# A change to a kernel

A Trainium2 kernel in Tile. Each change is traced through the code before it is run; then its result is given, and at the end why.

## The inputs

From the reference program:

~~~python
kernel_name = 'mk_cond_resid_d4_seqx_r4_9d0153'
~~~

The reference program's inputs, by name, type and shape:

~~~text
x: float32 [32, 64, 1024]
itok_B_78_3631: int32 [32]
itok_B_0_15: int32 [32]
itok_B_1_14: int32 [32]
itok_B_2_6: int32 [32]
L0_cond_log_dt: float32 [64]
L0_cond_C: float32 [64, 64, 2]
L0_cond_log_A_real: float32 [64, 64]
L0_cond_A_imag: float32 [64, 64]
L0_cond_D: float32 [64]
L1_cond_weight: float32 [16, 1024, 1024]
L2_cond_weight: float32 [16, 1024, 1024]
L3_cond_W_gate: float32 [2752, 1024]
L3_cond_W_up: float32 [2752, 1024]
L3_cond_W_down: float32 [1024, 2752]
L3_cond_A_gate: float32 [1, 16, 16, 1024]
L3_cond_B_gate: float32 [1, 16, 2752, 16]
L3_cond_A_up: float32 [1, 16, 16, 1024]
L3_cond_B_up: float32 [1, 16, 2752, 16]
L3_cond_A_down: float32 [1, 16, 16, 2752]
L3_cond_B_down: float32 [1, 16, 1024, 16]
~~~

## The kernel

This version passes the check below. Parts that the changes do not touch are left out, as marked.

~~~python
import math
from contextlib import ExitStack
import concourse.bass as bass
import concourse.tile as tile
from concourse import mybir
from concourse._compat import with_exitstack
F32 = mybir.dt.float32
F32R = mybir.dt.float32r
I32 = mybir.dt.int32
AF = mybir.ActivationFunctionType
ALU = mybir.AluOpType
SP = mybir.EngineType.SP
P = 128
B, H, L = 32, 64, 1024
NS = 64
KT = L // P
F = 2752
FT = F // P
TAIL = F - FT * P
R = 16
NE = 16
GB = 4
GT = GB * H
NG = B // GB
CHUNKS = (4, 8, 8, 8, 4)
TMAX = max(CHUNKS) * H
BLOCKS = (5, 4, 4, 4, 4)
NB = len(BLOCKS)
BMAX = max(BLOCKS)
FIRST = tuple(sum(BLOCKS[:k]) for k in range(NB))
ADW = BMAX * P
NQ = FT // 2 + 1
HG = 8
LQ = 32
KROW = P + L
TWO_PI = 2.0 * math.pi
MAGIC = 1.5 * 2.0**23
# ... lines 38 to 40 left out
LN2_HI = 0.693359375
LN2_LO = math.log(2.0) - LN2_HI
PI_IN = 3.1415925
CO_LVAL = 0
CO_PHI = CO_LVAL + 2 * LQ
CO_SGN = CO_PHI + 4
CO_POS = CO_SGN + 1
CO_GU = CO_POS + KT
CO_AD = CO_GU + 1
CO_BD = CO_AD + 1
CO_Q = CO_BD + 2
CO_K = CO_Q + NQ
CO_ID = CO_K + NB
CO_BM = CO_ID + P
CO_N = CO_BM + GT
@with_exitstack
def kernel_body(
    ctx: ExitStack,
    tc: tile.TileContext,
    consts: bass.AP,
    xt: bass.AP,
    xf: bass.AP,
    ssm: bass.AP,
    lens: bass.AP,
    ids: bass.AP,
    ids_lora: bass.AP,
# ... lines 67 to 76 left out
):
    nc = tc.nc
    starts = [sum(CHUNKS[:c]) for c in range(len(CHUNKS))]
    n_chunks = len(CHUNKS)
    cpool = ctx.enter_context(tc.tile_pool(name="cpool", bufs=1))
    xpool = ctx.enter_context(tc.tile_pool(name="xpool", bufs=2))
    wpool = ctx.enter_context(tc.tile_pool(name="wpool", bufs=W_BUFS))
    apool = ctx.enter_context(tc.tile_pool(name="apool", bufs=2))
    psum = ctx.enter_context(
        tc.tile_pool(name="psum", bufs=6, space=bass.MemoryType.PSUM)
    )
    psumy = ctx.enter_context(
        tc.tile_pool(name="psumy", bufs=1, space=bass.MemoryType.PSUM)
    )
    dram = ctx.enter_context(
        tc.tile_pool(name="dram", bufs=1, space=bass.MemoryType.DRAM)
    )
    def ps_tile(name):
        return psum.tile([P, 512], F32, tag="ps", name=name)
    cst = cpool.tile([P, CO_N], F32, tag="cst", name="cst")
    nc.sync.dma_start(cst, consts)
    ident = cst[:, CO_ID : CO_ID + P]
    bmask = cst[:, CO_BM : CO_BM + GT]
    def col(i):
        return cst[:, i : i + 1]
    ids_sb = cpool.tile([1, 2 * B], I32, tag="ids", name="ids_sb")
    nc.sync.dma_start(ids_sb, ids)
    il = cpool.tile([P, NG + n_chunks], I32, tag="il", name="il")
    nc.sync.dma_start(il, ids_lora)
    rows_gu = cpool.tile([P, NG], I32, tag="rgu", name="rows_gu")
    rows_bgu = cpool.tile([P, NG, NQ], I32, tag="rbgu", name="rows_bgu")
    rows_bd = cpool.tile([P, NG], I32, tag="rbd", name="rows_bd")
    rows_ad = cpool.tile([P, n_chunks, NB], I32, tag="rad", name="rows_ad")
    def lora_rows():
        gf = cpool.tile([P, NG], F32, tag="gf", name="gf")
        nc.vector.tensor_scalar(gf, il[:, :NG], float(R), col(CO_GU), ALU.mult, ALU.add)
        nc.vector.tensor_copy(rows_gu, gf)
        for g in range(NG):
            nc.vector.tensor_scalar(
                rows_bgu[:, g, :], cst[:, CO_Q : CO_Q + NQ], gf[:, g : g + 1], None, ALU.add
            )
        nc.vector.tensor_scalar(
            rows_bd, il[:, :NG], col(CO_BD), col(CO_BD + 1), ALU.mult, ALU.add
        )
        cf = cpool.tile([P, n_chunks], F32, tag="cf", name="cf")
        nc.vector.tensor_scalar(cf, il[:, NG:], float(R), col(CO_AD), ALU.mult, ALU.add)
        for c in range(n_chunks):
            nc.vector.tensor_scalar(
                rows_ad[:, c, :], cst[:, CO_K : CO_K + NB], cf[:, c : c + 1], None, ALU.add
            )
    xs = {}
    def x_tile(c):
        xs[c] = xpool.tile([P, KT, CHUNKS[c] * H], F32, tag="x", name=f"x{c}")
        return xs[c]
    def split(src, n, name):
        hi = wpool.tile([P, L], F32R, tag="hi", name=f"hi_{name}")
        lo = wpool.tile([P, L], F32R, tag="lo", name=f"lo_{name}")
        nc.scalar.copy(hi[:, :n], src)
        nc.vector.tensor_tensor(lo[:, :n], src, hi[:, :n], ALU.subtract)
        return hi, lo
    def load(src, n, name):
        raw = wpool.tile([P, L], F32, tag="raw", name=f"raw_{name}", bufs=RAW_BUFS)
        dst = raw[:, :n]
        if len(src.shape) == 3:
            dst = dst.rearrange("p (a b) -> p a b", a=src.shape[1])
        return raw, nc.sync.dma_start(dst, src)
    loads = []
    def adapter(w, layer, b):
        c = max(i for i in range(n_chunks) if starts[i] <= b)
        lo_col = (b - starts[c]) * H
        name = f"a{layer}_{b}"
        st = {}
        def begin():
            with ExitStack() as after:
                if len(loads) > 3:
                    after.enter_context(tc.issue_after(loads[-4]))
                st["e"] = nc.values_load(
                    ids_sb[0:1, layer * B + b : layer * B + b + 1],
                    engines=[SP],
                    min_val=0,
                    max_val=NE - 1,
                )
            cols = xs[c][:, :, lo_col : lo_col + H]
            hl = apool.tile([P, KT, 2, H], F32R, tag="hl", name=f"hl_{name}")
            nc.scalar.copy(hl[:, :, 0, :], cols)
            nc.vector.tensor_tensor(hl[:, :, 1, :], cols, hl[:, :, 0, :], ALU.subtract)
            st["hl"] = hl
            st["y"] = psumy.tile([P, L], F32, tag="y", name=f"y_{name}")
        def step(kt):
            if kt == 0:
                begin()
            raw, ld = load(
                w[bass.ds(st["e"], 1), :, kt * L : (kt + 1) * L].rearrange("e p f -> p (e f)"),
                L,
                f"{name}_{kt}",
            )
            if kt == KT - 1:
                loads.append(ld.ins)
            for part, wt in enumerate(split(raw, L, f"{name}_{kt}")):
                for o in range(2):
                    nc.tensor.matmul(
                        st["y"][:, o * 512 : (o + 1) * 512],
                        st["hl"][:, kt, :, :].rearrange("p s t -> p (s t)"),
                        wt[:, o * 512 : (o + 1) * 512],
                        start=(kt == 0 and part == 0),
                        stop=(kt == KT - 1 and part == 1),
                    )
            if kt == KT - 1:
                st["ysb"] = []
                for o in range(2):
                    ysb = apool.tile([P, 512], F32, tag="ysb", name=f"ysb_{name}_{o}", bufs=YSB_BUFS)
                    nc.scalar.copy(ysb, st["y"][:, o * 512 : (o + 1) * 512])
                    st["ysb"].append(ysb)
        def end():
            for o in range(2):
                ps = ps_tile(f"py_{name}_{o}")
                for i in range(4):
                    nc.tensor.transpose(
                        ps[:, i * P : (i + 1) * P],
                        st["ysb"][o][:, i * P : (i + 1) * P],
                        ident,
                    )
                pv = ps.rearrange("p (k s t) -> p k s t", k=4, s=2)
                cols = xs[c][:, 4 * o : 4 * o + 4, lo_col : lo_col + H]
                nc.vector.tensor_tensor(cols, pv[:, :, 0, :], cols, ALU.add)
                nc.vector.tensor_tensor(cols, pv[:, :, 1, :], cols, ALU.add)
        return [lambda kt=kt: step(kt) for kt in range(KT)], end
    def adapters(c):
        n = CHUNKS[c]
        order = []
        for i in range(n + 1):
            if i < n:
                order.append((w1, 0, starts[c] + i))
            if i > 0:
                order.append((w2, 1, starts[c] + i - 1))
        ready = None
        for w, layer, b in order:
            steps, end = adapter(w, layer, b)
            for i, s in enumerate(steps):
                s()
                if i == 1 and ready is not None:
                    ready()
                    ready = None
                yield
            if layer == 1 and b == starts[c] + n - 1:
                end()
            else:
                ready = end
    def ffn_pools():
        return ctx.enter_context(tc.tile_pool(name="fpool", bufs=1))
    def gather(table, index, width, tag, name, bufs):
        t = fpool.tile([P, width], F32, tag=tag, name=name, bufs=bufs)
        nc.gpsimd.indirect_dma_start(
            out=t,
            out_offset=None,
            in_=table,
            in_offset=bass.IndirectOffsetOnAxis(ap=index, axis=0),
        )
        return t
    def ffn(c):
        T = CHUNKS[c] * H
        G = T // GT
        g0 = starts[c] // GB
        x_c = xs[c]
        fhi = fpool.tile([P, KT, TMAX], F32R, tag="fhi", name=f"fhi_{c}")
        flo = fpool.tile([P, KT, TMAX], F32R, tag="flo", name=f"flo_{c}")
        for b in range(CHUNKS[c]):
            cols = slice(b * H, (b + 1) * H)
            nc.scalar.copy(fhi[:, :, cols], x_c[:, :, cols])
            nc.vector.tensor_tensor(
                flo[:, :, cols], x_c[:, :, cols], fhi[:, :, cols], ALU.subtract
            )
        def gcols(g):
            return slice(g * GT, (g + 1) * GT)
        lora = []
        for g in range(G):
            name = f"{c}_{g}"
            raw = gather(agu, rows_gu[:, g0 + g : g0 + g + 1], L, "gr", f"agu_{name}", 3)
            ahi = wpool.tile([P, L], F32R, tag="hi", name=f"aguh_{name}")
            alo = wpool.tile([P, L], F32R, tag="lo", name=f"agul_{name}")
            for q in range(0, KT, 4):
                ps = ps_tile(f"pa_{name}_{q}")
                for i in range(4):
                    nc.tensor.transpose(
# ... lines 261 to 277 left out
            tm = fpool.tile([P, GT], F32, tag="tm", name=f"tm_{name}")
            thi = fpool.tile([P, GT], F32R, tag=f"thi{g}", name=f"thi_{name}")
            tlo = fpool.tile([P, GT], F32R, tag=f"tlo{g}", name=f"tlo_{name}")
            tg = fpool.tile([P, GT], F32R, tag=f"tg{g}", name=f"tg_{name}")
            tu = fpool.tile([P, GT], F32R, tag=f"tu{g}", name=f"tu_{name}")
# ... lines 283 to 291 left out
        def bgu_piece(q):
            pieces = []
            for g in range(G):
# ... lines 295 to 298 left out
                sg = fpool.tile([P, 2 * P], F32R, tag=f"sg{g}", name=f"sg_{name}")
                su = fpool.tile([P, 2 * P], F32R, tag=f"su{g}", name=f"su_{name}")
# ... lines 301 to 305 left out
            return pieces
        def project(ps, hi, lo, n=P):
            for kt in range(KT):
                s = slice(kt * P, kt * P + n)
                for i, (wt, xx) in enumerate(((hi, fhi), (hi, flo), (lo, fhi))):
                    nc.tensor.matmul(
                        ps[:, :T],
                        wt[:, s],
                        xx[:, kt, :T],
                        start=(kt == 0 and i == 0),
                        stop=False,
                    )
        def lora_up(ps, g, pairs):
            for i, (wt, tt_) in enumerate(pairs):
                nc.tensor.matmul(
                    ps[:, gcols(g)], wt, tt_, start=False, stop=(g == G - 1 and i == len(pairs) - 1)
                )
        def down_rows(k):
            nj = BLOCKS[k] + (k == NB - 1)
            raw = gather(ad, rows_ad[:, c, k : k + 1], ADW, "gr", f"ad_{c}_{k}", 3)
            t = fpool.tile([P, BMAX, 2, 2, 64], F32R, tag="ads", name=f"ads_{c}_{k}")
# ... lines 327 to 345 left out
        acc = fpool.tile([P, TMAX], F32, tag="acc", name=f"acc_{c}")
        bts = bgu_piece(0)
        for k in range(NB):
            act = [
                fpool.tile([P, BMAX, TMAX], F32R, tag=f"act{i}", name=f"act{i}_{c}_{k}")
# ... lines 351 to 353 left out
            def gated(gate, up, n, ahi, alo, name):
                sg = fpool.tile([P, TMAX], F32, tag="sg", name=f"sgm_{name}", bufs=2)
                nc.scalar.activation(sg[:n, :T], gate, AF.Sigmoid)
                nc.vector.tensor_tensor(sg[:n, :T], sg[:n, :T], gate, ALU.mult)
                nc.vector.tensor_tensor(sg[:n, :T], sg[:n, :T], up, ALU.mult)
                nc.scalar.copy(ahi, sg[:n, :T])
                nc.vector.tensor_tensor(alo, sg[:n, :T], ahi, ALU.subtract)
# ... lines 361 to 391 left out
            if k == NB - 1:
# ... lines 393 to 397 left out
                for g in range(G):
                    thi, tlo, _, _ = lora[g]
                    sg, su = bts[g]
                    bh = fpool.tile([P, P], F32R, tag=f"bh{g}", name=f"bh_{c}_{g}")
                    bl = fpool.tile([P, P], F32R, tag=f"bl{g}", name=f"bl_{c}_{g}")
# ... lines 403 to 410 left out
                up = fpool.tile([P, TMAX], F32, tag="sg", name=f"upt_{c}", bufs=2)
# ... lines 412 to 440 left out
            if k == NB - 1:
                td = fpool.tile([P, TMAX], F32, tag="sg", name=f"td_{c}", bufs=2)
# ... lines 443 to 457 left out
            for ht in range(KT):
# ... lines 459 to 477 left out
                if k == NB - 1:
                    for g in range(G):
                        bh = fpool.tile(
                            [P, P], F32R, tag=f"bdh{g}", name=f"bdh_{c}_{ht}_{g}", bufs=2
                        )
                        bl = fpool.tile(
                            [P, P], F32R, tag=f"bdl{g}", name=f"bdl_{c}_{ht}_{g}", bufs=2
                        )
                        src = bdr[g][:, ht * P : (ht + 1) * P]
                        nc.scalar.copy(bh, src)
                        nc.vector.tensor_tensor(bl, src, bh, ALU.subtract)
                        lora_up(
                            ps,
# ... lines 491 to 495 left out
                        )
                nc.vector.tensor_tensor(x_c[:, ht, :], ps[:, :T], x_c[:, ht, :], ALU.add)
                if k == NB - 1:
                    nc.scalar.dma_start(
                        out[:, ht, starts[c] * H : starts[c] * H + T], x_c[:, ht, :]
                    )
                yield
    n_steps = 1 + 2 * FT + 1 + NB * KT
    spilled = convolution(tc, cst, xt, xf, ssm, lens, x_tile, ps_tile, dram, lora_rows, starts)
    for _ in adapters(0):
        pass
    fpool = ffn_pools()
    for c in range(n_chunks):
        other = iter(())
        n_other = 0
        if c + 1 < n_chunks:
            if c + 1 in spilled:
                nc.sync.dma_start(x_tile(c + 1), spilled[c + 1])
            other = adapters(c + 1)
            n_other = CHUNKS[c + 1] * 2 * KT
        done = 0
        for i, _ in enumerate(ffn(c)):
            want = min(n_other, (i + 1) * n_other // (n_steps - 2))
            while done < want:
                next(other)
                done += 1
        for _ in other:
            pass
RAW_BUFS = 6
W_BUFS = 5
YSB_BUFS = 2
def convolution(tc, cst, xt, xf, ssm, lens, x_tile, ps_tile, dram, lora_rows, starts):
    nc = tc.nc
    with ExitStack() as ctx:
        s1 = ctx.enter_context(tc.tile_pool(name="s1", bufs=1))
        s2 = ctx.enter_context(tc.tile_pool(name="s2", bufs=2))
        par = s1.tile([P, 6, H], F32, tag="par", name="par")
        nc.sync.dma_start(par, ssm)
        ln = s1.tile([P, B], I32, tag="len", name="ln")
        nc.sync.dma_start(ln, lens.partition_broadcast(P))
        aim, cre, cim, dskip = (par[:, i, :] for i in range(2, 6))
        n_small = [0]
        def small():
            n_small[0] += 1
            return s1.tile([P, H], F32, tag=f"sm{n_small[0]}", name=f"sm{n_small[0]}")
        def col(i):
            return cst[:, i : i + 1]
        def tt(o, a, b, op):
            nc.vector.tensor_tensor(o, a, b, op)
            return o
        def sine(theta, phi, turns, new):
            k, r = new("k"), new("r")
            nc.vector.tensor_scalar(k, theta, 1.0 / TWO_PI, turns, ALU.mult, ALU.add)
            nc.vector.tensor_scalar(k, k, MAGIC, MAGIC, ALU.add, ALU.subtract)
            nc.vector.scalar_tensor_tensor(r, k, -C1, theta, ALU.mult, ALU.add)
            nc.vector.scalar_tensor_tensor(r, k, -C2, r, ALU.mult, ALU.add)
            nc.vector.scalar_tensor_tensor(r, k, -C3, r, ALU.mult, ALU.add)
            nc.vector.tensor_scalar(r, r, phi, PI_IN, ALU.add, ALU.min)
            nc.vector.tensor_scalar(r, r, -PI_IN, None, ALU.max)
            s = new("s")
            nc.scalar.activation(s, r, AF.Sin)
            return s
        def exponential(v):
            n = v.shape[1]
            def new(name, dtype=F32):
                return s1.tile([P, n], dtype, tag=f"ex{name}", name=f"ex{name}")
            k, r, q, e = new("k"), new("r"), new("q"), new("e", I32)
            nc.vector.tensor_scalar(k, v, 1.0 / math.log(2.0), MAGIC, ALU.mult, ALU.add)
            nc.vector.tensor_scalar(k, k, MAGIC, -126.0, ALU.subtract, ALU.max)
            nc.vector.tensor_scalar(k, k, 127.0, None, ALU.min)
            nc.vector.scalar_tensor_tensor(r, k, -LN2_HI, v, ALU.mult, ALU.add)
            nc.vector.scalar_tensor_tensor(r, k, -LN2_LO, r, ALU.mult, ALU.add)
            nc.vector.tensor_scalar(q, r, 1.0 / math.factorial(8), None, ALU.mult)
            for i in range(7, 0, -1):
                nc.vector.scalar_tensor_tensor(
                    q, q, 1.0 / math.factorial(i), r, ALU.add, ALU.mult
                )
            nc.vector.tensor_scalar(e, k, 127.0, None, ALU.add)
            nc.vector.tensor_scalar(e, e, 23, None, ALU.logical_shift_left)
            nc.vector.scalar_tensor_tensor(
                k, q, 1.0, e.bitcast(F32), ALU.add, ALU.mult
            )
            return k
        x, y = small(), small()
        ex = exponential(par[:, 0:2, :].rearrange("p i h -> p (i h)"))
        dt, ea = ex[:, :H], ex[:, H:]
        nc.vector.scalar_tensor_tensor(x, ea, -1.0, dt, ALU.mult, ALU.mult)
        tt(y, aim, dt, ALU.mult)
        t, em, ep = small(), small(), small()
        nc.scalar.activation(t, x, AF.Tanh, scale=0.5)
        nc.vector.tensor_scalar(em, t, -1.0, 1.0, ALU.mult, ALU.add)
        nc.vector.reciprocal(em, em)
        nc.vector.scalar_tensor_tensor(em, t, 2.0, em, ALU.mult, ALU.mult)
        nc.vector.tensor_scalar(ep, em, 1.0, None, ALU.add)
        yh = small()
        nc.vector.tensor_scalar(yh, y, 0.5, None, ALU.mult)
        sh = sine(yh, 0.0, 0.0, lambda _: small())
        ch = sine(yh, math.pi / 2, 0.25, lambda _: small())
        zr, zi, u = small(), small(), small()
        nc.vector.scalar_tensor_tensor(u, ep, 2.0, sh, ALU.mult, ALU.mult)
        tt(zi, u, ch, ALU.mult)
        tt(u, u, sh, ALU.mult)
        tt(zr, em, u, ALU.subtract)
        nr, ni, v = small(), small(), small()
        tt(nr, zr, cre, ALU.mult)
        tt(v, zi, cim, ALU.mult)
        tt(nr, nr, v, ALU.subtract)
        tt(ni, zr, cim, ALU.mult)
        tt(v, zi, cre, ALU.mult)
        tt(ni, ni, v, ALU.add)
        den, w, ctr, cti = small(), small(), small(), small()
        tt(den, ea, ea, ALU.mult)
        tt(w, aim, aim, ALU.mult)
        tt(den, den, w, ALU.add)
        nc.vector.reciprocal(den, den)
        nc.vector.tensor_scalar(den, den, col(CO_SGN), None, ALU.mult)
        tt(ctr, ni, aim, ALU.mult)
        tt(w, nr, ea, ALU.mult)
        tt(ctr, ctr, w, ALU.subtract)
        tt(ctr, ctr, den, ALU.mult)
        tt(cti, ni, ea, ALU.mult)
        tt(w, nr, aim, ALU.mult)
        nc.vector.scalar_tensor_tensor(cti, cti, -1.0, w, ALU.mult, ALU.subtract)
        tt(cti, cti, den, ALU.mult)
        lnf = s1.tile([P, B], F32, tag="lnf", name="lnf")
        nc.vector.tensor_copy(lnf, ln)
        mask = s1.tile([P, KT, B], F32, tag="mask", name="mask")
        for kt in range(KT):
            nc.vector.tensor_scalar(
                mask[:, kt, :], lnf, col(CO_POS + kt), None, ALU.is_gt
            )
        maskf = mask.rearrange("p k b -> p (k b)")
        zero = s1.tile([HG, P], F32, tag="zero", name="zero")
        nc.vector.memset(zero, 0.0)
        xs = []
        for c, n in enumerate(CHUNKS):
            if c < 2:
                xs.append(x_tile(c))
            else:
                xs.append(s1.tile([P, KT, n * H], F32, tag=f"xc{c}", name=f"xc{c}"))
            nc.scalar.dma_start(xs[c], xt[:, :, starts[c] * H : (starts[c] + n) * H])
        def kernels(g):
            h0 = g * HG
            shape = [P, HG, LQ]
            def over_l(ap):
                return ap[:, h0 : h0 + HG].unsqueeze(2).to_broadcast(shape)
            def over_h(at):
                return cst[:, at : at + LQ].unsqueeze(1).to_broadcast(shape)
            n = [0]
            def big(tag):
                n[0] += 1
                return s1.tile(shape, F32, tag=f"b{tag}", name=f"b{tag}{g}_{n[0]}")
            def powers(at, tag):
                theta, rho = big(f"th{tag}"), big(f"rho{tag}")
                tt(theta, over_l(y), over_h(at), ALU.mult)
                tt(rho, over_l(x), over_h(at), ALU.mult)
                nc.scalar.activation(rho, rho, AF.Exp)
                return theta, rho
            th1, rho1 = powers(CO_LVAL, "1")
            th2, rho2 = powers(CO_LVAL + LQ, "2")
            def flat_sine(theta, i, tag):
                return sine(
                    theta.rearrange("p h l -> p (h l)"),
                    col(CO_PHI + i),
                    col(CO_PHI + 2 + i),
                    lambda q: big(q if q == "k" else f"{q}{tag}").rearrange("p h l -> p (h l)"),
                ).rearrange("p (h l) -> p h l", l=LQ)
            p1 = flat_sine(th1, 0, "p")
            q1 = flat_sine(th1, 1, "q")
            p2 = flat_sine(th2, 0, "e")
            gt = s2.tile(shape, F32, tag="gt", name=f"gt{g}")
            et = s2.tile(shape, F32, tag="et", name=f"et{g}")
            tt(et, p2, rho2, ALU.mult)
            tt(p1, p1, over_l(ctr), ALU.mult)
            tt(q1, q1, over_l(cti), ALU.mult)
            tt(p1, p1, q1, ALU.add)
            tt(gt, p1, rho1, ALU.mult)
            ps = ps_tile(f"pk{g}")
            for i in range(HG):
                nc.tensor.matmul(
                    ps[:LQ, i * LQ : (i + 1) * LQ],
                    gt[:, i, :],
                    et[:, i, :],
                    start=True,
                    stop=True,
                )
            ks = s2.tile([LQ, HG, LQ], F32, tag="ks", name=f"ks{g}")
            nc.vector.tensor_copy(ks.rearrange("a h b -> a (h b)"), ps[:LQ, : HG * LQ])
            k0 = ks[0:1, :, 0]
            tt(k0, k0, dskip[0:1, h0 : h0 + HG], ALU.add)
            kp = dram.tile([HG, KROW], F32, tag=f"kp{g}", name=f"kp{g}")
            nc.scalar.dma_start(kp[:, :P], zero)
            nc.scalar.dma_start(kp[:, P:].rearrange("h (a b) -> a h b", b=LQ), ks)
            return kp
        def convolve(g, kp):
            for h0 in range(0, HG, 4):
                ha = g * HG + h0
                uf = s2.tile([P, 4, KT, B], F32, tag="uf", name=f"uf{ha}")
                nc.sync.dma_start(uf, xf[:, ha : ha + 4])
                tmp = s2.tile([P, 4, KT * B], F32, tag="tmp", name=f"tmp{ha}", bufs=1)
                for i in range(0, 4, 2):
                    hk = s2.tile([P, 2, L], F32, tag="hk", name=f"hk{ha + i}")
                    nc.sync.dma_start(
                        hk,
                        bass.AP(
                            tensor=kp.tensor,
                            offset=kp[h0 + i : h0 + i + 1, 1:2].offset,
                            ap=[[1, P], [KROW, 2], [1, L]],
                        ),
                    )
                    ps = ps_tile(f"pc{ha + i}").rearrange("p (i t) -> p i t", i=2)
                    for j in range(2):
                        for d in range(KT):
                            nc.tensor.matmul(
                                ps[:, j, d * B :],
                                hk[:, j, d * P : (d + 1) * P],
                                uf[:, i + j, : KT - d, :].rearrange("p k b -> p (k b)"),
                                start=(d == 0),
                                stop=(d == KT - 1),
                            )
                    tt(
                        tmp[:, i : i + 2, :],
                        ps,
                        maskf.unsqueeze(1).to_broadcast([P, 2, KT * B]),
                        ALU.mult,
                    )
                tv = tmp.rearrange("p i (k b) -> p k b i", b=B)
                for c, n in enumerate(CHUNKS):
                    xv = xs[c].rearrange("p k (b h) -> p k b h", h=H)[:, :, :, ha : ha + 4]
                    bs = slice(starts[c], starts[c] + n)
                    tt(xv, xv, tv[:, :, bs, :], ALU.add)
        ready = kernels(0)
        for g in range(H // HG):
            nxt = kernels(g + 1) if g + 1 < H // HG else None
            convolve(g, ready)
            ready = nxt
        lora_rows()
        spilled = {}
        for c in range(2, len(CHUNKS)):
            t = dram.tile([P, KT, CHUNKS[c] * H], F32, tag=f"xd{c}", name=f"xd{c}")
            nc.scalar.dma_start(t, xs[c])
            spilled[c] = t
        return spilled
def _constants(np):
    p = np.arange(P)
    im = p >= NS
    c = np.zeros((P, CO_N), np.float32)
    c[:, CO_LVAL : CO_LVAL + LQ] = LQ * np.arange(LQ)
    c[:, CO_LVAL + LQ : CO_LVAL + 2 * LQ] = np.arange(LQ)
    for i, turns in enumerate((np.where(im, 0.0, 0.25), np.where(im, 0.25, 0.5))):
        c[:, CO_PHI + i] = TWO_PI * turns
        c[:, CO_PHI + 2 + i] = turns
    c[:, CO_SGN] = np.where(im, -2.0, 2.0)
    c[:, CO_POS : CO_POS + KT] = p[:, None] + P * np.arange(KT)
    c[:, CO_GU] = NE * R * (p // 64) + p % R
    c[:, CO_AD] = p % R
    c[:, CO_BD] = np.where(p < 64, 0, R)
    c[:, CO_BD + 1] = np.where(p < 64, NE * R + p, p % R)
    c[:, CO_Q : CO_Q + NQ] = 2 * NE * R * np.arange(NQ)
    c[:, CO_K : CO_K + NB] = NE * R * np.arange(NB)
    c[:, CO_ID : CO_ID + P] = np.eye(P)
    c[:, CO_BM : CO_BM + GT] = 0.5 * (p[:, None] % 64 // R == np.arange(GT) // H)
    return c
def _layouts(np, v):
    cont = np.ascontiguousarray
    def pad(a, axis, size):
        width = [(0, 0)] * a.ndim
        width[axis] = (0, size - a.shape[axis])
        return np.pad(a, width)
    x = v["x"].reshape(B, H, KT, P)
    xt = x.transpose(3, 2, 0, 1).reshape(P, KT, B * H)
    xf = x[..., ::-1].transpose(3, 1, 2, 0)
    def states(a):
        return np.concatenate([a.T, a.T])
    c = v["L0_cond_C"]
    ssm = np.stack(
        [
            np.broadcast_to(v["L0_cond_log_dt"], (P, H)),
            states(v["L0_cond_log_A_real"]),
            states(v["L0_cond_A_imag"]),
            states(c[..., 0]),
# ... lines 777 to 780 left out
    )
    def adapters(w):
        return w.transpose(0, 2, 1).reshape(NE, KT, P, L).transpose(0, 2, 1, 3).reshape(NE, P, KT * L)
    def hidden(w):
        n = w.shape[0] // P
        return w.reshape(n, P, KT, P).transpose(0, 3, 2, 1).reshape(n, P, L)
# ... lines 787 to 796 left out
    def b_rows(b):
        b = pad(b[0].transpose(0, 2, 1).reshape(NE * R, F), 1, NQ * 2 * P)
        return b.reshape(NE * R, NQ, 2 * P).transpose(1, 0, 2)
# ... lines 800 to 805 left out
    columns = [np.tile(np.repeat(lora[g * GB : (g + 1) * GB], R), 2) for g in range(NG)]
    at = 0
    for n in CHUNKS:
        columns.append(np.tile(np.repeat(lora[at : at + n], R), 8 // n))
# ... lines 810 to 829 left out
def kernel(**inputs):
# ... lines 831 to 835 left out
    args = [
        nc.dram_tensor(
# ... lines 838 to 841 left out
    out = nc.dram_tensor("out_y", (P, KT, B * H), F32, kind="ExternalOutput").ap()
# ... lines 843 to 851 left out
~~~

## The check

Each version is built for the chip and then run in the instruction-level simulator with its race detector on. The run must end, and the outputs must be finite and agree with the reference within bounds. A version can fail by a data race, a semaphore race, a deadlock, NaN or inf, wrong values, a read of memory that it has not written, or a refusal by the build. The simulator fills memory that was never written with NaN and refuses most reads of bytes that still belong to an earlier tile. Tile gives a tile its slot at its first write; tiles of one tag take their slots in the order in which the code first writes them, while other ready work may be reordered; a deadlock over slots is found when the kernel is built.

## Change 1, to the kernel above

~~~diff
--- before.py
+++ after.py
@@ -30,7 +30,6 @@
 FIRST = tuple(sum(BLOCKS[:k]) for k in range(NB))
 ADW = BMAX * P
 NQ = FT // 2 + 1
-HG = 8
 LQ = 32
 KROW = P + L
 TWO_PI = 2.0 * math.pi
@@ -93,8 +92,12 @@
     )
     def ps_tile(name):
         return psum.tile([P, 512], F32, tag="ps", name=name)
+    ahead = ExitStack()
+    before = ahead.enter_context(tc.tile_pool(name="before", bufs=1))
+    par = before.tile([P, 6, H], F32, tag="par", name="par")
+    nc.sync.dma_start(par, ssm)
     cst = cpool.tile([P, CO_N], F32, tag="cst", name="cst")
-    nc.sync.dma_start(cst, consts)
+    nc.scalar.dma_start(cst, consts)
     ident = cst[:, CO_ID : CO_ID + P]
     bmask = cst[:, CO_BM : CO_BM + GT]
     def col(i):
@@ -103,6 +106,8 @@
     nc.sync.dma_start(ids_sb, ids)
     il = cpool.tile([P, NG + n_chunks], I32, tag="il", name="il")
     nc.sync.dma_start(il, ids_lora)
+    ln = before.tile([P, B], I32, tag="len", name="ln")
+    nc.sync.dma_start(ln, lens.partition_broadcast(P))
     rows_gu = cpool.tile([P, NG], I32, tag="rgu", name="rows_gu")
     rows_bgu = cpool.tile([P, NG, NQ], I32, tag="rbgu", name="rows_bgu")
     rows_bd = cpool.tile([P, NG], I32, tag="rbd", name="rows_bd")
@@ -128,17 +133,33 @@
     def x_tile(c):
         xs[c] = xpool.tile([P, KT, CHUNKS[c] * H], F32, tag="x", name=f"x{c}")
         return xs[c]
+    early = {}
     def split(src, n, name):
-        hi = wpool.tile([P, L], F32R, tag="hi", name=f"hi_{name}")
-        lo = wpool.tile([P, L], F32R, tag="lo", name=f"lo_{name}")
+        first = early.get("pool")
+        if first is not None:
+            hi = first.tile([P, L], F32R, tag=f"hi_{name}", name=f"hi_{name}")
+            lo = src.bitcast(F32R)
+        else:
+            hi = wpool.tile([P, L], F32R, tag="hi", name=f"hi_{name}")
+            lo = wpool.tile([P, L], F32R, tag="lo", name=f"lo_{name}")
         nc.scalar.copy(hi[:, :n], src)
-        nc.vector.tensor_tensor(lo[:, :n], src, hi[:, :n], ALU.subtract)
+        with ExitStack() as after:
+            if early.get("after") is not None:
+                after.enter_context(tc.issue_after(early["after"]))
+            nc.vector.tensor_tensor(lo[:, :n], src, hi[:, :n], ALU.subtract)
         return hi, lo
     def load(src, n, name):
-        raw = wpool.tile([P, L], F32, tag="raw", name=f"raw_{name}", bufs=RAW_BUFS)
+        first = early.get("pool")
+        if first is not None:
+            raw = first.tile([P, L], F32, tag=f"raw_{name}", name=f"raw_{name}")
+        else:
+            raw = wpool.tile([P, L], F32, tag="raw", name=f"raw_{name}", bufs=RAW_BUFS)
         dst = raw[:, :n]
         if len(src.shape) == 3:
             dst = dst.rearrange("p (a b) -> p a b", a=src.shape[1])
+        elif len(src.shape) == 5:
+            _, a, b, c, d = src.shape
+            dst = dst.rearrange("p (a b c d) -> p a b c d", a=a, b=b, c=c, d=d)
         return raw, nc.sync.dma_start(dst, src)
     loads = []
     def adapter(w, layer, b):
@@ -222,6 +243,19 @@
                 end()
             else:
                 ready = end
+    def late_x(c):
+        n = CHUNKS[c]
+        x = x_tile(c)
+        nc.sync.dma_start(x, xt[:, :, starts[c] * H : (starts[c] + n) * H])
+        xv = x.rearrange("p k (b h) -> p b k h", h=H)
+        b0 = starts[c] - starts[2]
+        for q in range(0, H // 4, 4):
+            raw, _ = load(late[:, q : q + 4, b0 : b0 + n], 4 * n * KT * 4, f"y{c}_{q}")
+            rv = raw[:, : 4 * n * KT * 4].rearrange("p (g b k i) -> p g b k i", g=4, b=n, k=KT)
+            for g in range(4):
+                h = (q + g) * 4
+                cols = xv[:, :, :, h : h + 4]
+                nc.vector.tensor_tensor(cols, rv[:, g], cols, ALU.add)
     def ffn_pools():
         return ctx.enter_context(tc.tile_pool(name="fpool", bufs=1))
     def gather(table, index, width, tag, name, bufs):
@@ -501,16 +535,26 @@
                     )
                 yield
     n_steps = 1 + 2 * FT + 1 + NB * KT
-    spilled = convolution(tc, cst, xt, xf, ssm, lens, x_tile, ps_tile, dram, lora_rows, starts)
-    for _ in adapters(0):
-        pass
+    with ahead:
+        early["pool"] = before
+        late, last = convolution(
+            tc, cst, par, ln, xt, xf, x_tile, ps_tile, dram, starts
+        )
+        with tc.issue_after(last):
+            lora_rows()
+        early["after"] = None
+        for i, _ in enumerate(adapters(0)):
+            if i == N_EARLY - 1:
+                early["pool"] = None
+            elif i == N_EARLY + W_BUFS:
+                early["after"] = None
     fpool = ffn_pools()
     for c in range(n_chunks):
         other = iter(())
         n_other = 0
         if c + 1 < n_chunks:
-            if c + 1 in spilled:
-                nc.sync.dma_start(x_tile(c + 1), spilled[c + 1])
+            if c > 0:
+                late_x(c + 1)
             other = adapters(c + 1)
             n_other = CHUNKS[c + 1] * 2 * KT
         done = 0
@@ -524,16 +568,25 @@
 RAW_BUFS = 6
 W_BUFS = 5
 YSB_BUFS = 2
-def convolution(tc, cst, xt, xf, ssm, lens, x_tile, ps_tile, dram, lora_rows, starts):
+N_EARLY = 3
+GROUPS = (4, 8, 12, 12, 12, 16)
+HG = max(GROUPS)
+HK_BUFS = 3
+def convolution(tc, cst, par, ln, xt, xf, x_tile, ps_tile, dram, starts):
     nc = tc.nc
     with ExitStack() as ctx:
         s1 = ctx.enter_context(tc.tile_pool(name="s1", bufs=1))
         s2 = ctx.enter_context(tc.tile_pool(name="s2", bufs=2))
-        par = s1.tile([P, 6, H], F32, tag="par", name="par")
-        nc.sync.dma_start(par, ssm)
-        ln = s1.tile([P, B], I32, tag="len", name="ln")
-        nc.sync.dma_start(ln, lens.partition_broadcast(P))
         aim, cre, cim, dskip = (par[:, i, :] for i in range(2, 6))
+        n_groups = len(GROUPS)
+        firsts = [sum(GROUPS[:g]) for g in range(n_groups)]
+        made = {}
+        zero = s1.tile([HG, P], F32, tag="zero", name="zero")
+        nc.vector.memset(zero, 0.0)
+        kps = []
+        for g, n in enumerate(GROUPS):
+            kps.append(dram.tile([n, KROW], F32, tag=f"kp{g}", name=f"kp{g}"))
+            nc.scalar.dma_start(kps[g][:, :P], zero[:n])
         n_small = [0]
         def small():
             n_small[0] += 1
@@ -581,42 +634,44 @@
         dt, ea = ex[:, :H], ex[:, H:]
         nc.vector.scalar_tensor_tensor(x, ea, -1.0, dt, ALU.mult, ALU.mult)
         tt(y, aim, dt, ALU.mult)
-        t, em, ep = small(), small(), small()
-        nc.scalar.activation(t, x, AF.Tanh, scale=0.5)
-        nc.vector.tensor_scalar(em, t, -1.0, 1.0, ALU.mult, ALU.add)
-        nc.vector.reciprocal(em, em)
-        nc.vector.scalar_tensor_tensor(em, t, 2.0, em, ALU.mult, ALU.mult)
-        nc.vector.tensor_scalar(ep, em, 1.0, None, ALU.add)
-        yh = small()
-        nc.vector.tensor_scalar(yh, y, 0.5, None, ALU.mult)
-        sh = sine(yh, 0.0, 0.0, lambda _: small())
-        ch = sine(yh, math.pi / 2, 0.25, lambda _: small())
-        zr, zi, u = small(), small(), small()
-        nc.vector.scalar_tensor_tensor(u, ep, 2.0, sh, ALU.mult, ALU.mult)
-        tt(zi, u, ch, ALU.mult)
-        tt(u, u, sh, ALU.mult)
-        tt(zr, em, u, ALU.subtract)
-        nr, ni, v = small(), small(), small()
-        tt(nr, zr, cre, ALU.mult)
-        tt(v, zi, cim, ALU.mult)
-        tt(nr, nr, v, ALU.subtract)
-        tt(ni, zr, cim, ALU.mult)
-        tt(v, zi, cre, ALU.mult)
-        tt(ni, ni, v, ALU.add)
-        den, w, ctr, cti = small(), small(), small(), small()
-        tt(den, ea, ea, ALU.mult)
-        tt(w, aim, aim, ALU.mult)
-        tt(den, den, w, ALU.add)
-        nc.vector.reciprocal(den, den)
-        nc.vector.tensor_scalar(den, den, col(CO_SGN), None, ALU.mult)
-        tt(ctr, ni, aim, ALU.mult)
-        tt(w, nr, ea, ALU.mult)
-        tt(ctr, ctr, w, ALU.subtract)
-        tt(ctr, ctr, den, ALU.mult)
-        tt(cti, ni, ea, ALU.mult)
-        tt(w, nr, aim, ALU.mult)
-        nc.vector.scalar_tensor_tensor(cti, cti, -1.0, w, ALU.mult, ALU.subtract)
-        tt(cti, cti, den, ALU.mult)
+        ctr, cti = small(), small()
+        def states():
+            t, em, ep = small(), small(), small()
+            nc.scalar.activation(t, x, AF.Tanh, scale=0.5)
+            nc.vector.tensor_scalar(em, t, -1.0, 1.0, ALU.mult, ALU.add)
+            nc.vector.reciprocal(em, em)
+            nc.vector.scalar_tensor_tensor(em, t, 2.0, em, ALU.mult, ALU.mult)
+            nc.vector.tensor_scalar(ep, em, 1.0, None, ALU.add)
+            yh = small()
+            nc.vector.tensor_scalar(yh, y, 0.5, None, ALU.mult)
+            sh = sine(yh, 0.0, 0.0, lambda _: small())
+            ch = sine(yh, math.pi / 2, 0.25, lambda _: small())
+            zr, zi, u = small(), small(), small()
+            nc.vector.scalar_tensor_tensor(u, ep, 2.0, sh, ALU.mult, ALU.mult)
+            tt(zi, u, ch, ALU.mult)
+            tt(u, u, sh, ALU.mult)
+            tt(zr, em, u, ALU.subtract)
+            nr, ni, v = small(), small(), small()
+            tt(nr, zr, cre, ALU.mult)
+            tt(v, zi, cim, ALU.mult)
+            tt(nr, nr, v, ALU.subtract)
+            tt(ni, zr, cim, ALU.mult)
+            tt(v, zi, cre, ALU.mult)
+            tt(ni, ni, v, ALU.add)
+            den, w = small(), small()
+            tt(den, ea, ea, ALU.mult)
+            tt(w, aim, aim, ALU.mult)
+            tt(den, den, w, ALU.add)
+            nc.vector.reciprocal(den, den)
+            nc.vector.tensor_scalar(den, den, col(CO_SGN), None, ALU.mult)
+            tt(ctr, ni, aim, ALU.mult)
+            tt(w, nr, ea, ALU.mult)
+            tt(ctr, ctr, w, ALU.subtract)
+            tt(ctr, ctr, den, ALU.mult)
+            tt(cti, ni, ea, ALU.mult)
+            tt(w, nr, aim, ALU.mult)
+            nc.vector.scalar_tensor_tensor(cti, cti, -1.0, w, ALU.mult, ALU.subtract)
+            tt(cti, cti, den, ALU.mult)
         lnf = s1.tile([P, B], F32, tag="lnf", name="lnf")
         nc.vector.tensor_copy(lnf, ln)
         mask = s1.tile([P, KT, B], F32, tag="mask", name="mask")
@@ -624,54 +679,55 @@
             nc.vector.tensor_scalar(
                 mask[:, kt, :], lnf, col(CO_POS + kt), None, ALU.is_gt
             )
-        maskf = mask.rearrange("p k b -> p (k b)")
-        zero = s1.tile([HG, P], F32, tag="zero", name="zero")
-        nc.vector.memset(zero, 0.0)
+        n_here = starts[2]
+        n_late = B - n_here
         xs = []
-        for c, n in enumerate(CHUNKS):
-            if c < 2:
-                xs.append(x_tile(c))
-            else:
-                xs.append(s1.tile([P, KT, n * H], F32, tag=f"xc{c}", name=f"xc{c}"))
-            nc.scalar.dma_start(xs[c], xt[:, :, starts[c] * H : (starts[c] + n) * H])
+        for c in range(2):
+            xs.append(x_tile(c))
+            nc.scalar.dma_start(xs[c], xt[:, :, starts[c] * H : starts[c + 1] * H])
+        late = dram.tile([P, H // 4, n_late, KT, 4], F32, tag="late", name="late")
         def kernels(g):
-            h0 = g * HG
-            shape = [P, HG, LQ]
+            h0, n_h = firsts[g], GROUPS[g]
+            shape = [P, n_h, LQ]
             def over_l(ap):
-                return ap[:, h0 : h0 + HG].unsqueeze(2).to_broadcast(shape)
+                return ap[:, h0 : h0 + n_h].unsqueeze(2).to_broadcast(shape)
             def over_h(at):
                 return cst[:, at : at + LQ].unsqueeze(1).to_broadcast(shape)
             n = [0]
-            def big(tag):
+            def big(tag, pool=s1):
                 n[0] += 1
-                return s1.tile(shape, F32, tag=f"b{tag}", name=f"b{tag}{g}_{n[0]}")
-            def powers(at, tag):
-                theta, rho = big(f"th{tag}"), big(f"rho{tag}")
-                tt(theta, over_l(y), over_h(at), ALU.mult)
-                tt(rho, over_l(x), over_h(at), ALU.mult)
-                nc.scalar.activation(rho, rho, AF.Exp)
-                return theta, rho
-            th1, rho1 = powers(CO_LVAL, "1")
-            th2, rho2 = powers(CO_LVAL + LQ, "2")
+                t = pool.tile([P, HG, LQ], F32, tag=f"b{tag}", name=f"b{tag}{g}_{n[0]}")
+                return t[:, :n_h, :]
+            def product(a, at, tag):
+                t = big(tag)
+                tt(t, over_l(a), over_h(at), ALU.mult)
+                return t
+            rho1 = product(x, CO_LVAL, "rho1")
+            nc.scalar.activation(rho1, rho1, AF.Exp)
+            rho2 = product(x, CO_LVAL + LQ, "rho2")
+            nc.scalar.activation(rho2, rho2, AF.Exp)
+            yield
+            th1 = product(y, CO_LVAL, "th1")
+            th2 = product(y, CO_LVAL + LQ, "th2")
             def flat_sine(theta, i, tag):
                 return sine(
                     theta.rearrange("p h l -> p (h l)"),
                     col(CO_PHI + i),
                     col(CO_PHI + 2 + i),
-                    lambda q: big(q if q == "k" else f"{q}{tag}").rearrange("p h l -> p (h l)"),
+                    lambda q: big(q if q == "k" else f"r{tag}").rearrange("p h l -> p (h l)"),
                 ).rearrange("p (h l) -> p h l", l=LQ)
             p1 = flat_sine(th1, 0, "p")
             q1 = flat_sine(th1, 1, "q")
             p2 = flat_sine(th2, 0, "e")
-            gt = s2.tile(shape, F32, tag="gt", name=f"gt{g}")
-            et = s2.tile(shape, F32, tag="et", name=f"et{g}")
+            gt = big("gt")
+            et = big("et")
             tt(et, p2, rho2, ALU.mult)
             tt(p1, p1, over_l(ctr), ALU.mult)
             tt(q1, q1, over_l(cti), ALU.mult)
             tt(p1, p1, q1, ALU.add)
             tt(gt, p1, rho1, ALU.mult)
             ps = ps_tile(f"pk{g}")
-            for i in range(HG):
+            for i in range(n_h):
                 nc.tensor.matmul(
                     ps[:LQ, i * LQ : (i + 1) * LQ],
                     gt[:, i, :],
@@ -679,63 +735,70 @@
                     start=True,
                     stop=True,
                 )
-            ks = s2.tile([LQ, HG, LQ], F32, tag="ks", name=f"ks{g}")
-            nc.vector.tensor_copy(ks.rearrange("a h b -> a (h b)"), ps[:LQ, : HG * LQ])
+            ks = s1.tile([LQ, HG, LQ], F32, tag="ks", name=f"ks{g}")[:, :n_h, :]
+            made[g] = nc.vector.tensor_copy(
+                ks.rearrange("a h b -> a (h b)"), ps[:LQ, : n_h * LQ]
+            )
             k0 = ks[0:1, :, 0]
-            tt(k0, k0, dskip[0:1, h0 : h0 + HG], ALU.add)
-            kp = dram.tile([HG, KROW], F32, tag=f"kp{g}", name=f"kp{g}")
-            nc.scalar.dma_start(kp[:, :P], zero)
-            nc.scalar.dma_start(kp[:, P:].rearrange("h (a b) -> a h b", b=LQ), ks)
-            return kp
-        def convolve(g, kp):
-            for h0 in range(0, HG, 4):
-                ha = g * HG + h0
+            tt(k0, k0, dskip[0:1, h0 : h0 + n_h], ALU.add)
+            nc.scalar.dma_start(kps[g][:, P:].rearrange("h (a b) -> a h b", b=LQ), ks)
+        def convolve(g):
+            for h0 in range(0, GROUPS[g], 4):
+                ha = firsts[g] + h0
                 uf = s2.tile([P, 4, KT, B], F32, tag="uf", name=f"uf{ha}")
                 nc.sync.dma_start(uf, xf[:, ha : ha + 4])
-                tmp = s2.tile([P, 4, KT * B], F32, tag="tmp", name=f"tmp{ha}", bufs=1)
+                here = s2.tile([P, 4, KT, n_here], F32, tag="here", name=f"here{ha}")
+                there = s2.tile([P, n_late, KT, 4], F32, tag="there", name=f"there{ha}")
                 for i in range(0, 4, 2):
-                    hk = s2.tile([P, 2, L], F32, tag="hk", name=f"hk{ha + i}")
+                    hk = s2.tile([P, 2, L], F32, tag="hk", name=f"hk{ha + i}", bufs=HK_BUFS)
                     nc.sync.dma_start(
                         hk,
                         bass.AP(
-                            tensor=kp.tensor,
-                            offset=kp[h0 + i : h0 + i + 1, 1:2].offset,
+                            tensor=kps[g].tensor,
+                            offset=kps[g][h0 + i : h0 + i + 1, 1:2].offset,
                             ap=[[1, P], [KROW, 2], [1, L]],
                         ),
                     )
-                    ps = ps_tile(f"pc{ha + i}").rearrange("p (i t) -> p i t", i=2)
+                    ps = ps_tile(f"pc{ha + i}").rearrange("p (i k b) -> p i k b", i=2, b=B)
                     for j in range(2):
                         for d in range(KT):
                             nc.tensor.matmul(
-                                ps[:, j, d * B :],
+                                ps[:, j, d:, :].rearrange("p k b -> p (k b)"),
                                 hk[:, j, d * P : (d + 1) * P],
                                 uf[:, i + j, : KT - d, :].rearrange("p k b -> p (k b)"),
                                 start=(d == 0),
                                 stop=(d == KT - 1),
                             )
-                    tt(
-                        tmp[:, i : i + 2, :],
-                        ps,
-                        maskf.unsqueeze(1).to_broadcast([P, 2, KT * B]),
-                        ALU.mult,
-                    )
-                tv = tmp.rearrange("p i (k b) -> p k b i", b=B)
-                for c, n in enumerate(CHUNKS):
+                    for bs, dst in (
+                        (slice(0, n_here), here[:, i : i + 2]),
+                        (
+                            slice(n_here, B),
+                            there[:, :, :, i : i + 2].rearrange("p b k i -> p i k b"),
+                        ),
+                    ):
+                        n = bs.stop - bs.start
+                        tt(
+                            dst,
+                            ps[:, :, :, bs],
+                            mask[:, :, bs].unsqueeze(1).to_broadcast([P, 2, KT, n]),
+                            ALU.mult,
+                        )
+                nc.scalar.dma_start(late[:, ha // 4], there)
+                hv = here.rearrange("p i k b -> p k b i")
+                for c in range(2):
                     xv = xs[c].rearrange("p k (b h) -> p k b h", h=H)[:, :, :, ha : ha + 4]
-                    bs = slice(starts[c], starts[c] + n)
-                    tt(xv, xv, tv[:, :, bs, :], ALU.add)
-        ready = kernels(0)
-        for g in range(H // HG):
-            nxt = kernels(g + 1) if g + 1 < H // HG else None
-            convolve(g, ready)
-            ready = nxt
-        lora_rows()
-        spilled = {}
-        for c in range(2, len(CHUNKS)):
-            t = dram.tile([P, KT, CHUNKS[c] * H], F32, tag=f"xd{c}", name=f"xd{c}")
-            nc.scalar.dma_start(t, xs[c])
-            spilled[c] = t
-        return spilled
+                    tt(xv, xv, hv[:, :, starts[c] : starts[c + 1], :], ALU.add)
+        gens = [kernels(g) for g in range(n_groups)]
+        next(gens[0])
+        states()
+        for _ in gens[0]:
+            pass
+        for g in range(n_groups):
+            if g + 1 < n_groups:
+                for _ in gens[g + 1]:
+                    pass
+            convolve(g)
+        return late, made[n_groups - 1].ins
 def _constants(np):
     p = np.arange(P)
     im = p >= NS
~~~

### Trace

1. Hunks, in order.
- Constants: `HG = 8` goes. `GROUPS = (4, 8, 12, 12, 12, 16)`, `HG = max(GROUPS)` = 16, `N_EARLY = 3` and `HK_BUFS = 3` arrive.
- New SBUF pool `before`, bufs=1, holds `par`, `ln` and the early adapter tiles. `cst` loads on the scalar queue.
- `split`/`load`: while `early["pool"]` is set, tags are unique per name and `lo` is `src.bitcast(F32R)`.
- `late_x(c)` loads x and adds convolution pieces from DRAM `late`.
- Driver: `with ahead:`, `lora_rows` under `issue_after(last)`, and `late_x(c + 1)` for c > 0.
- `convolution`: DRAM `kps` zeroed first; `states()` is a closure; only chunks 0 and 1 stay in SBUF.
- `kernels(g)` becomes a generator. `big` makes `[P, HG, LQ]` tiles in `s1`, and the sine tag lambda changes. `gt`, `et`, `ks` move to bufs=1.
- `convolve(g)`: `here`/`there` replace `tmp`, and `there` goes to `late`.

2. Do the group sizes hold? 4+8+12+12+12+16 = 64 = H, with firsts 0, 4, 12, 24, 36, 48. Each is a multiple of 4, so `late[:, ha // 4]` covers indices 0..15. For the last group `ps[:LQ, i * LQ : (i + 1) * LQ]` ends at 512 columns, exactly one 2 KiB bank. The PSUM pools hold 6 + 2 = 8 banks.

3. Names and first writers. `par` and `ln` are written by DMA before convolution reads them. `ctr`, `cti` are written in `states()`, which runs between `next(gens[0])` and the rest of `gens[0]`, before `over_l(ctr)` is traced. `zero` is set by memset before the kps DMAs. `made[5]` is set before it is returned. All are written first.

4. `hk` reads kps row h from element 1, and its last element is 1 + 127 + 1023 = 1151, inside KROW = 1152. Columns 0..127 come from `zero`, 128..1151 from `ks`. In bounds.

5. Convolution matmuls: `ps[:, j, d:, :]` flattens to columns d·32..255 of half j, the same columns as before. The j=1 start clears bits over the whole bank, as the Trainium skill's PSUM page says, but the j=0 group is finished and its data stays. Each mask multiply reads one PSUM input; the mask is in SBUF. Its operands have three free dims, (2, 8, 12) or (2, 8, 20), the same count as the old `xv` add.

6. `late_x`: for n=8, 4·8·8·4 = 1024 = L; for n=4 it is 512. The five-dim branch gives `dst` the shape `[P, 4, n, 8, 4]`, matching `late[:, q : q + 4, b0 : b0 + n]`. `b0` is 0, 8, 16 for c=2, 3, 4, ending at 20 = n_late. Each late cell is written once by `nc.scalar.dma_start(late[:, ha // 4], there)`, and Tile orders the DRAM read after it. x2 takes x0's slot after `ffn(0)`. Clean.

7. Early split: steps i=0, 1, 2 of adapter 0 draw `raw_*` and `hi_*` from `before`; after i == 2 the pool entry is None. `lo` overwrites raw elementwise after `hi` is made, and the subtraction reads the same elements it writes. The matmuls read the same tile, so they are tracked. `early["after"]` is only ever None, so that branch adds nothing.

8. Space in bytes per partition. cpool: 1952+256+64+32+352+32+128+32+32 = 2880. xpool 2·16384 = 32768. wpool 20480+20480+24576 = 65536. apool 8192+4096 = 12288. before: 1536+128+6·4096 = 26240. s1: 22 smalls 5632, exponential 2048, zero 512, lnf 128, mask 1024, `ks` 2048, and ten `big` tags (rho1, rho2, th1, th2, k, rp, rq, re, gt, et) 20480, together 31872. s2: uf 8192, here 3072, there 5120, hk 24576 = 40960. Total 212544 against about 212,800. It fits by about 300 bytes. Ten `big` tags raises a question: where did `s` go?

9. The lambda is `lambda q: big(q if q == "k" else f"r{tag}")`. In `sine`, `k, r = new("k"), new("r")` gives r the tag `brp` for the first call. Later `s = new("s")` also has q != "k", so its tag is again `brp`. The pool is `s1` with bufs=1. Before the change the tags were `brp` and `bsp`, two slots.

10. Does anything write s before r has been read for the last time? The first write of s is `nc.scalar.activation(s, r, AF.Sin)`. The same instruction reads r. By hand, in group 0, call "p": r takes the only `brp` slot at `scalar_tensor_tensor(r, k, -C1, theta, ...)`. Three more vector ops and the clamps rewrite it. The Sin activation then needs a slot for s. The slot is free only once r is released, the release depends on all of r's accessors, and the activation is one of them. It therefore waits on a release that waits on it.

11. Could in-place use close this? It would if s were the same tile object, as with `activation(rho1, rho1, AF.Exp)`, where one tile is both input and output. Here `big` calls `pool.tile` twice, so there are two tiles. No printed line gives `brp` a `bufs` above 1, and `big` passes none. Reordering other work does not help, since the cycle lies inside one instruction. What remains uncertain is whether the builder lets an instruction's last-read input hand its slot to its output; the stated release rule gives no such path.

12. Do the other bufs=1 tags cycle? `bk`: k of "p" ends at the -C3 step, before k of "q" is written. `bgt`/`bet`: the group's matmuls release them without needing the next group. `ks` is released by its DMA. `bth1` is released after the q sine. `states()` uses `lambda _: small()`, where every tile has its own tag. Only `brp`, `brq` and `bre` cycle.

13. Weighing: bounds, shapes, first writers and space all close, space by only about 300 bytes. The tag shared by r and s with a single slot is met in group 0 on every schedule. The forecast is a slot deadlock found when the kernel is built. The residual doubt is that the tight fit seems to count on this sharing.

Verdict before the run: it deadlocks (chance of passing: 27 in 100).

### Result

The version deadlocked.

~~~text
DeadlockException: Deadlock detected!
Tile uf8_504 (needed by I-505, InstDMACopy from kernel.py::749) is waiting for a slot of tag 'uf' of pool 's2' (bufs=2); all of that tag's slots are held by uf0_339, uf4_455.
Tile brho11_1_276 (needed by I-277, InstTensorTensor from kernel.py::597) is waiting for a slot of tag 'brho1' of pool 's1' (bufs=1); all of that tag's slots are held by brho10_1_154.
Tile brho21_2_279 (needed by I-280, InstTensorTensor from kernel.py::597) is waiting for a slot of tag 'brho2' of pool 's1' (bufs=1); all of that tag's slots are held by brho20_2_157.
Tile bth12_3_394 (needed by I-395, InstTensorTensor from kernel.py::597) is waiting for a slot of tag 'bth1' of pool 's1' (bufs=1); all of that tag's slots are held by bth11_3_282.
Tile bth22_4_396 (needed by I-397, InstTensorTensor from kernel.py::597) is waiting for a slot of tag 'bth2' of pool 's1' (bufs=1); all of that tag's slots are held by bth21_4_284.
Tile bk1_8_297 (needed by I-299, InstTensorScalarPtr from kernel.py::601) is waiting for a slot of tag 'bk' of pool 's1' (bufs=1); all of that tag's slots are held by bk1_5_286.
Tile brp0_7_236 (needed by I-237, InstActivation from kernel.py::609) is waiting for a slot of tag 'brp' of pool 's1' (bufs=1); all of that tag's slots are held by brp0_6_228.
Tile brq0_10_247 (needed by I-248, InstActivation from kernel.py::609) is waiting for a slot of tag 'brq' of pool 's1' (bufs=1); all of that tag's slots are held by brq0_9_239.
Tile bre0_13_258 (needed by I-259, InstActivation from kernel.py::609) is waiting for a slot of tag 'bre' of pool 's1' (bufs=1); all of that tag's slots are held by bre0_12_250.
Tile x2_6779 (needed by I-6780, InstDMACopy from kernel.py::249) is waiting for a slot of tag 'x' of pool 'xpool' (bufs=2); all of that tag's slots are held by x0_149, x1_151.
[cut]
~~~

## Trying a fix

Step 10 found it: brp0_7, the output s of I-237 (line 609), waits on brp0_6, its input r; brq0_10/brq0_9 and bre0_13/bre0_12 likewise. A repair must write the sine over r, because three more 2048-byte slots exceed the roughly 300 bytes left. The message is cut.

~~~diff
--- before.py
+++ after.py
@@ -606,7 +606,6 @@
             nc.vector.tensor_scalar(r, r, phi, PI_IN, ALU.add, ALU.min)
             nc.vector.tensor_scalar(r, r, -PI_IN, None, ALU.max)
-            s = new("s")
-            nc.scalar.activation(s, r, AF.Sin)
-            return s
+            nc.scalar.activation(r, r, AF.Sin)
+            return r
         def exponential(v):
             n = v.shape[1]
~~~

One tile is now input and output of the Sin activation, as in `activation(rho1, rho1, AF.Exp)`, so no slot waits on its own instruction. The waits on uf, bk, bth1 and brho1 should follow from that cycle. The two calls in `states()` drop one small each, so the total falls by 512 to 212032 bytes. A fault behind the deadlock, for instance in `late_x`, the bitcast `lo` or the cut lines, remains possible, but the printed orders close. Chance of passing: 77 in 100.

The patched version was refused by the build.

~~~text
DOES NOT COMPILE: [INTERNAL_ERROR] [NCC_INLA001] Unhandled exception with message: === BIR verification failed ===
Reason: Instruction output is consumed by FP32r matmult I-1417 but is not rounded to FP32r
Instruction: I-1411
Opcode: DMACopy
Instruction Source: (DMACopy: I-1411)Source Kernel "kernel:"File "kernel.py",line 163
Output index: 0
Argument AP:
Access Pattern: [[1024,128],[1,1024]]
Offset: 0
Memory Location: {raw_a0_0_0_1410}@SB<0,131648>(128x4096)#Internal DebugInfo: <raw_a0_0_0_1410||[128, 1024]>
[cut]
~~~

### A second try, on top of the first

The run shows that the slot deadlock is gone, and a fault that it hid now shows. The message, which is cut, names DMACopy I-1411 (line 163), whose output raw_a0_0_0_1410 feeds the FP32r matmul I-1417 without being rounded. In `split` the early branch sets `lo = src.bitcast(F32R)`, so the matmul's `wt` for part 1 is the raw tile. Its first writer is the `dma_start` in `load`, with F32 data. The later subtraction rewrites it as F32R, but the verifier also rejects the DMA as a writer of that memory location. The bitcast line set this off; step 7 checked only tracking. A repair can give `lo` a tile that only the subtraction writes. The free "lo" slots of `wpool` serve without new space, whereas a separate tile in `before` would cost 4096 bytes a step.

~~~diff
--- before.py
+++ after.py
@@ -139,5 +139,5 @@
         if first is not None:
             hi = first.tile([P, L], F32R, tag=f"hi_{name}", name=f"hi_{name}")
-            lo = src.bitcast(F32R)
+            lo = wpool.tile([P, L], F32R, tag="lo", name=f"lo_{name}")
         else:
             hi = wpool.tile([P, L], F32R, tag="hi", name=f"hi_{name}")
~~~

All three early `lo` tiles are now written only by the F32R subtraction, and `hi` only by the F32R copy, as in the branch that passed. Three early steps take three of the five `wpool` slots, released by their own matmuls, so no new cycle arises; the total stays 212032 bytes. No other F32R bitcast is printed. The build got past scheduling, so what remains is another refusal in the build, or a race or wrong values in the simulator. Chance of passing: 83 in 100.

The patched version passed the check.

The run confirms both edits together, on the simulator and not on a chip. The patch cures both faults. It gives up reusing the raw tile for `lo`; three early `lo` tiles now share the five `wpool` slots. "step 7 checked only tracking" is false: it also checked the elementwise overwrite. "A repair must write the sine over r" is too strong: `HK_BUFS = 2` would free 8192 bytes, which is room for three more 2048-byte slots. One place is left to mend: `early["after"]` is only ever set to None, so the ordering in `split` never acts.

## Why change 1 failed

The stated slot rule decides it: a tile takes its slot at its first write, and the release waits for every accessor, so one instruction cannot release the slot that its own output needs. Before the change, `f"{q}{tag}"` kept the two tiles apart. The second rule comes from the build's message: here, a load from a kernel input whose output an FP32r matmul consumes must round to FP32r, and this load was counted as such although the subtraction overwrites its values before the matmul reads them. Separate `lo` tiles had met it.

On a chip. The build stops while the instructions are being ordered, so no program exists and nothing reaches a chip.

The trace in hindsight. Steps 9 and 10 decided the deadlock. Step 11's doubt is settled: the builder does not hand a last-read input's slot to the output. Step 12's list of cycles agrees with the entries printed, and with the patched version getting past the slots.

Step 7 missed the second fault. It followed the order of accesses to `lo`, but not the dtype of the load that also writes that tile.

Step 8's total recounts to 212544 bytes; the unpatched version stopped on slots, and the patched version, at 212032, passed. Step 10 miscounts the rewrites of r: after the -C1 step there are two more `scalar_tensor_tensor` ops and two clamping `tensor_scalar` ops. The cycle does not depend on that count.

To carry over. When a change merges pool tags or reuses a tile to save space, check for each tag that, where a tile is first written while all the tag's slots are held, some holder can be released without waiting for that instruction or for anything that depends on it. With bufs=1, an instruction that reads the old tile and first writes the new one fails this; an in-place operation must name the same tile object. For the data that an FP32r matmul reads, check also that each copy, subtraction and load from a kernel input that writes there rounds to that dtype, even where a later write replaces its values.
